# A change to a kernel

A Trainium2 kernel in raw Bass. Each change is traced through the code before it is run; then its result is given, and at the end why.

## The inputs

From the reference program:

~~~python
kernel_name = 'mk_prb_d1_jaxref_r8_8f213f'
~~~

The reference program's inputs, by name, type and shape:

~~~text
L0_attn_x: float32 [4, 1024, 128]
L0_attn_W_attn: float32 [384, 128]
L0_attn_W_proj: float32 [128, 128]
L0_attn_lora_attn_A: float32 [128, 64]
L0_attn_lora_attn_B: float32 [64, 384]
L0_attn_lora_proj_A: float32 [128, 64]
L0_attn_lora_proj_B: float32 [64, 128]
L0_attn_bn_gamma: float32 [384]
L0_attn_bn_beta: float32 [384]
L0_ffn_W_fc: float32 [512, 128]
L0_ffn_ln_w: float32 [512]
L0_ffn_ln_b: float32 [512]
L0_ffn_W_proj: float32 [128, 512]
~~~

## The kernel

This version passes the check below. Parts that the changes do not touch are left out, as marked.

~~~python
from contextlib import ExitStack
import concourse.bass as bass
from concourse import mybir
F32, F16, BF16 = mybir.dt.float32, mybir.dt.float16, mybir.dt.bfloat16
ALU = mybir.AluOpType
ACT = mybir.ActivationFunctionType
AXX = mybir.AxisListType.X
REDUCE_ABSMAX = bass.bass_isa.ReduceOp.absmax
P = 128
BATCH, T, C, R, H = 4, 1024, 128, 64, 512
TOKENS = BATCH * T
NT = TOKENS // P
GT = 4
NG = NT // GT
QT = T // P
HC = H // P
LN_EPS, BN_EPS, Q_EPS = 1e-5, 1e-5, 1e-6
XS = 16.0
# ... lines 19 to 21 left out
SLOTS = 2
MASKED = -float(2 ** 36)
ORDER = [0, 2, 4, 6, 7, 5, 3, 1]
# ... lines 25 to 30 stand in the diff
def block_kernel(nc, x_d, w_d, lora_d, out_d):
    x_v = x_d.rearrange("b (n p) c -> p (b n) c", p=P)
    out_v = out_d.rearrange("b (n p) c -> p (b n) c", p=P)
    with ExitStack() as ctx:
        def sb(name, shape, dt=F32):
            return ctx.enter_context(nc.sbuf_tensor(name, shape, dt))
        def sem(name):
            return ctx.enter_context(nc.semaphore(name))
        x_sb = sb("x_sb", [P, NT, C])
        w_sb = sb("w_sb", [P, W_COLS + N_COLS])
        lora_sb = sb("lora_sb", [R, L_END])
        ident = sb("ident", [P, P])
        ident_bf = sb("ident_bf", [P, P], BF16)
        mask_bf = sb("mask_bf", [P, P], BF16)
# ... lines 45 to 51 stand in the diff
        ln_tmp = sb("ln_tmp", [P, 3, NT])
        ln_nmean = sb("ln_nmean", [P, NT])
# ... lines 54 to 59 stand in the diff
        below = sb("below", [P, H], F16)
        wq_fc = sb("wq_fc", [P, H], F16)
        wq_pf = sb("wq_pf", [P, HC, C], F16)
        wq_pf32 = sb("wq_pf32", [P, HC, C])
        lnb_bc = sb("lnb_bc", [P, HC, P])
        lnw_abs = sb("lnw_abs", [P, 2])
        lnw_s = sb("lnw_s", [P, HC])
        ffn_scale = sb("ffn_scale", [P, 2])
        wm = sb("wm", [P, 3, C])
        wmT = sb("wmT", [P, 3 * C])
        woT = sb("woT", [P, C])
        two_proj = sb("two_proj", [P, C])
        gram = sb("gram", [P, C + 1])
# ... lines 73 to 77 left out
        amax = sb("amax", [P, 10])
        m_f = sb("m_f", [P, C + 1])
        u_f = sb("u_f", [P, C])
# ... lines 81 to 84 left out
        bias4 = sb("bias4", [P, GT, C])
        g_ring = sb("g_ring", [P, 2, GT, H])
# ... lines 87 to 91 left out
        z_hi = sb("z_hi", [P, 2, HC, GT * P], F16)
        z_lo = sb("z_lo", [P, 2, HC, GT * P], F16)
# ... lines 94 to 103 left out
        rowsum_s = sb("rowsum_s", [P, 4])
        rinv = sb("rinv", [P, 4])
        banks = ctx.enter_context(nc.psum_tensor("banks", [P, 8, 512], F32))
# ... lines 107 to 118 stand in the diff
        xn_act, xn_pool, xT_done, xhi_done, xlo_done, gram_done = (
# ... lines 120 to 125 stand in the diff
        zT_done, zhi_done, zlo_done, f_done, fout_done, fadd_done = (
            sem("zT_done"), sem("zhi_done"), sem("zlo_done"), sem("f_done"), sem("fout_done"), sem("fadd_done"))
        gram_cp, bn_z, bn_arg, bn_pow, bn_w, m_mm = (
            sem("gram_cp"), sem("bn_z"), sem("bn_arg"), sem("bn_pow"), sem("bn_w"), sem("m_mm"))
        m_abs, m_all, m_split, bias_done = sem("m_abs"), sem("m_all"), sem("m_split"), sem("bias_done")
        q_mm, qhi_done, qlo_done = sem("q_mm"), sem("qhi_done"), sem("qlo_done")
        u_mm, uhi_done, ulo_done, badd_done = sem("u_mm"), sem("uhi_done"), sem("ulo_done"), sem("badd_done")
# ... lines 133 to 138 left out
        def wait(eng, semaphore, value):
            if not isinstance(value, int) or value > 0:
                eng.wait_ge(semaphore, value)
        class Sequence:
            def __init__(self, eng, semaphore):
                self.eng, self.semaphore, self.count = eng, semaphore, 0
# ... lines 145 to 152 stand in the diff
        def tokens(n, k=1):
# ... lines 154 to 163 stand in the diff
                    sp.wait_ge(fin_done, QT * b + k + 1 + SLOTS)
                    sp.dma_start(out_v[:, row, :], x_sb[:, row, :]).then_inc(out_done, 16)
            sp.wait_ge(out_done, 16 * NT)
# ... lines 167 to 210 stand in the diff
                    pool.wait_ge(farg_done, 2 * g + half + 1)
                    seq.link(nc.gpsimd.tensor_tensor(f_r[:, u, 0, two], f_arg[:, u, 0, two], neg_half[:, 0:2], ALU.pow))
                    nc.gpsimd.tensor_tensor(f_r[:, u, 1, two], f_r[:, u, 0, two], f_arg[:, u, 1, two],
                                            ALU.mult).then_inc(fr_done, 1)
                    pool.wait_ge(fr_done, 2 * g + half + 1)
                    for t in range(2 * half, 2 if half == 0 else 3):
                        nc.gpsimd.tensor_scalar(g_ring[:, u, t, :], g_ring[:, u, t, :], f_r[:, u, 0, t:t + 1],
                                                f_r[:, u, 1, t:t + 1], ALU.mult, ALU.add).then_inc(z_pool, 1)
            def f_add(g):
                pool.wait_ge(fout_done, g + 1)
                rows = x_sb[:, GT * g:GT * (g + 1), :].rearrange("p t c -> p (t c)")
                nc.gpsimd.tensor_tensor(rows, rows, f_out[:, g % 2, :], ALU.add).then_inc(fadd_done, 1)
# ... lines 223 to 239 stand in the diff
            def exp_bias(b, k):
                n, par = QT * b + k, k % 2
                pool.wait_ge(max_done, n + 1)
                nc.gpsimd.tensor_tensor(nbias[:, par:par + 1], nmax[:, par:par + 1], amax[:, 8:9],
                                        ALU.mult).then_inc(nb_done, 1)
            def scale_sum(b, k):
                n, slot = QT * b + k, k % 4
# ... lines 247 to 258 left out
            with pool.Fori(0, BATCH - 1) as b:
                attend(b, False)
            attend(BATCH - 1, True)
# ... lines 262 to 311 stand in the diff
                nc.scalar.activation(g_ring[:, u, 3, :], g_ring[:, u, 3, :], ACT.Identity, bias=f_r[:, u, 1, 3:4],
# ... lines 313 to 342 stand in the diff
            with act.Fori(0, NG // 2) as p:
                for u in range(2):
                    g = 2 * p + u
                    act.wait_ge(q_mm, g + 1)
                    nc.scalar.activation(qT_hi[:, tokens(GT * g, GT)], banks[:, 5 + 2 * u, :], ACT.Identity,
                                         bias=amax[:, 9:10]).then_inc(qhi_done, 1)
                    act.wait_ge(u_mm, g + 1)
                    nc.scalar.activation(u_hi[:, bass.ds(GT * g, GT), :], banks[:, 6 - 6 * u, :], ACT.Copy).then_inc(uhi_done, 1)
            def exps(b, k):
                n, par, slot, width = QT * b + k, k % 2, k % 4, P * (ORDER[k] + 1)
# ... lines 353 to 384 left out
        def _(dve):
            seq = Sequence(dve, dve_seq)
            dve.sem_inc(qlo_done, SLOTS)
# ... lines 388 to 460 stand in the diff
            def f_stats(g, u):
                def stats(t):
                    dve.wait_ge(gelu_done, GT * g + t + 1)
                    seq.mark(nc.vector.bn_stats(fst[:, u, t, :], g_ring[:, u, t, :]))
                def aggregate(half):
                    for t in (2 * half, 2 * half + 1):
                        seq.mark(nc.vector.bn_aggr(f_mv[:, u, t, :], fst[:, u, t, :]))
                def arguments(half):
                    two = slice(2 * half, 2 * half + 2)
                    nc.vector.tensor_scalar(f_arg[:, u, 1, two], f_mv[:, u, two, 0], -1.0, None, ALU.mult)\
                        .then_inc(fneg_done, 1)
                    nc.vector.tensor_scalar(f_arg[:, u, 0, two], f_mv[:, u, two, 1], LN_EPS, None, ALU.add)\
                        .then_inc(farg_done, 1)
# ... lines 474 to 480 stand in the diff
                arguments(0)
                aggregate(1)
                seq.settle()
                arguments(1)
            F_STATS = 2 * GT
            def z_low(g, u):
# ... lines 487 to 497 stand in the diff
            seq.link(nc.vector.tensor_scalar(bn[:, 1, :], zb[:, :, C], 1.0 / (XS * TOKENS), None, ALU.mult))
            seq.link(nc.vector.tensor_tensor(bn[:, 2, :], bn[:, 1, :], bn[:, 1, :], ALU.mult))
            seq.link(nc.vector.scalar_tensor_tensor(bn[:, 3, :], bn[:, 0, :], 1.0 / (XS * XS * TOKENS), bn[:, 2, :],
# ... lines 501 to 506 stand in the diff
            seq.link(nc.vector.tensor_tensor(bn[:, 8, :], beta_c, bn[:, 7, :], ALU.subtract))
            seq.mark(nc.vector.tensor_tensor(bn[:, 9, 0:1], bn[:, 6, 0:1], bn[:, 6, 1:2], ALU.mult))
            nc.vector.tensor_tensor(bn[:, 10, 0:1], bn[:, 8, 0:1], bn[:, 6, 1:2], ALU.mult).then_inc(bn_w, 1)
            nc.vector.tensor_scalar(wv_scaled[:], wm[:, 2, :], bn[:, 6, 2:3], None, ALU.mult).then_inc(bn_w, 1)
# ... lines 511 to 527 stand in the diff
            seq.settle()
            seq.mark(nc.vector.reciprocal(amax[:, 6:8], amax[:, 4:6]))
            seq.mark(nc.vector.tensor_scalar(amax[:, 8:9], amax[:, 4:5], float(C) ** -0.5 / (XS * XS), None, ALU.mult))
# ... lines 531 to 535 left out
            seq.mark(nc.vector.tensor_copy(u_hi_w[:], u_f[:]))
            seq.mark(nc.vector.tensor_scalar(amax[:, 9:10], m_f[:, C:C + 1], XS, None, ALU.mult))
            seq.settle()
# ... lines 539 to 554 stand in the diff
                    g = 2 * p + u
                    dve.wait_ge(qhi_done, g + 1)
                    nc.vector.scalar_tensor_tensor(qT_lo[:, tokens(GT * g, GT)], banks[:, 5 + 2 * u, :], amax[:, 9:10],
                                                   qT_hi[:, tokens(GT * g, GT)], ALU.add, ALU.subtract).then_inc(qlo_done, 1)
# ... lines 559 to 562 left out
            def row_max(b, k):
                n, par = QT * b + k, k % 2
                dve.wait_ge(s_done, n + 1)
                nc.vector.tensor_reduce(
                    nmax[:, par:par + 1],
                    banks[:, 2 * par:2 * par + 2, :].rearrange("p a n -> p (a n)")[:, 0:P * (ORDER[k] + 1)],
                    axis=AXX, op=ALU.max, negate=True).then_inc(max_done, 1)
            def e_low(b, k):
                n, par = QT * b + k, k % 2
                dve.wait_ge(pv_done, n - 1 + SLOTS)
                for c in range(CHUNKS[k]):
                    j0, j1 = GT * c, min(GT * (c + 1), ORDER[k] + 1)
                    dve.wait_ge(ehi_done, BATCH_CHUNKS * b + CHUNK0[k] + c + 1)
                    nc.vector.scalar_tensor_tensor(eT_lo[:, par, j0:j1, :].rearrange("p j t -> p (j t)"),
                                                   banks[:, 5 + (CHUNK0[k] + c) % 2, 0:P * (j1 - j0)], ES,
                                                   eT_hi[:, par, j0:j1, :].rearrange("p j t -> p (j t)"),
                                                   ALU.mult, ALU.subtract).then_inc(elo_done, 1)
            def row_inverse(b, k):
                n, slot = QT * b + k, k % 4
                dve.wait_ge(sum_done, n + 1)
                seq.mark(nc.vector.reciprocal(rinv[:, slot:slot + 1], rowsum_s[:, slot:slot + 1]))
            def finish(b, k):
# ... lines 585 to 591 stand in the diff
            row_max(0, 0)
            row_max(0, 1)
            e_low(0, 0)
# ... lines 595 to 611 left out
            attend(BATCH - 1, True)
        @block.tensor
        def _(pe):
# ... lines 615 to 702 stand in the diff
            mm(banks[:, 7, 257:257 + C], bv_bc[:], two_proj[:], start=True, stop=False)
# ... lines 704 to 718 stand in the diff
                for u in range(2):
                    g = 2 * p + u
                    xs = tokens(GT * g, GT)
                    q_bank = banks[:, 5 + 2 * u, :]
                    pe.wait_ge(qlo_done, g - 1 + SLOTS)
                    pe.wait_ge(ulo_done, g - 1 + SLOTS)
# ... lines 725 to 727 left out
                    for t in range(GT):
                        n, to = GT * g + t, banks[:, 6 - 6 * u, tokens(t)]
                        mm(to, xT_hi[:, tokens(n)], u_hi_w[:], start=True, stop=False)
                        mm(to, xT_hi[:, tokens(n)], u_lo_w[:], start=False, stop=False)
                        last = mm(to, xT_lo[:, tokens(n)], u_hi_w[:], start=False, stop=True)
# ... lines 733 to 749 left out
            def transpose_probs(b, k):
                n, par = QT * b + k, k % 2
                pe.wait_ge(exp_done, n + 1 + SLOTS)
                for c in range(CHUNKS[k]):
                    chunk = CHUNK0[k] + c
                    pe.wait_ge(elo_done, BATCH_CHUNKS * b + chunk - 1 + SLOTS)
                    for j in range(GT * c, min(GT * (c + 1), ORDER[k] + 1)):
                        last = nc.tensor.transpose(banks[:, 5 + chunk % 2, tokens(j - GT * c)], e_ring[:, par, tokens(j)],
                                                   ident[:])
                    last.then_inc(eT_done, 1)
            def attend_values(b, k):
                n, par, blocks = QT * b + k, k % 2, ORDER[k] + 1
                pe.wait_ge(elo_done, BATCH_CHUNKS * b + CHUNK0[k] + CHUNKS[k] + SLOTS)
                pe.wait_ge(fin_done, n - 1 + SLOTS)
                to = banks[:, 4 + 3 * par, 0:C]
                for j in range(blocks):
                    vh = u_hi[:, bass.ds(QT * b + j, 1), :].rearrange("p o c -> p (o c)")
                    vl = u_lo[:, bass.ds(QT * b + j, 1), :].rearrange("p o c -> p (o c)")
                    mm(to, eT_hi[:, par, j, :], vh, start=(j == 0), stop=False)
# ... lines 769 to 774 stand in the diff
            def attend(b, last):
                for k in range(QT):
# ... lines 777 to 811 left out
~~~

## The check

Each version is built for the chip and then run in the instruction-level simulator with its race detector on. The run must end, and the outputs must be finite and agree with the reference within bounds. A version can fail by a data race, a semaphore race, a deadlock, NaN or inf, wrong values, a read of memory that it has not written, or a refusal by the build. The simulator fills memory that was never written with NaN and refuses most reads of bytes that still belong to an earlier tile. The race detector takes semaphore waits and drains, with what follows from them, as order. Queue order serves between TensorE's matmuls and transposes, except in the row-tile case below; on another engine it does not order a compute instruction's write after an earlier compute instruction's read, whatever the distance. It also counts as data races, when nothing orders them, two engines on one PSUM bank and 32-partition quadrant, reads included; two matmuls from different row tiles of one tiling mode into one bank and quadrant; and two Pool instructions in which different Q7 cores both read or both write the same 16 partitions, the cores being counted from each operand's start partition. A wait on an engine's compute instruction covers its earlier compute instructions. Most reads of SBUF or PSUM bytes last written under another tensor's name are refused, padding included.

## Change 1, to the kernel above

~~~diff
--- before.py
+++ after.py
@@ -25,6 +25,11 @@
 CHUNKS = [1 if i < GT else 2 for i in ORDER]
 CHUNK0 = [sum(CHUNKS[:k]) for k in range(QT)]
 BATCH_CHUNKS = sum(CHUNKS)
+LN_BLOCKS = [(0, 4), (4, 8), (8, 16), (16, 24), (24, 32)]
+LN_BLOCK_OF = [next(i for i, (a, b) in enumerate(LN_BLOCKS) if a <= GT * g < b) for g in range(NG)]
+XN_SLOTS = 4
+XT_BANKS = [5, 6]
+ZT_BANKS = [2, 3, 5, 6]
 W_FC, W_PF, W_QKV, W_QKVT, W_O, W_OT, W_COLS = 0, 512, 1024, 1408, 1792, 1920, 2048
 N_COLS = 2 * HC + 6
 L_AT, L_B, L_PAT, L_PB, L_END = 0, 128, 512, 640, 768
@@ -45,7 +50,7 @@
         ones = sb("ones", [P, P])
         az = sb("az", [R, 3, 3 * C])
         neg_half = sb("neg_half", [P, 2 * GT])
-        xn_ring = sb("xn_ring", [P, 2, GT, C + 1])
+        xn_ring = sb("xn_ring", [P, XN_SLOTS, GT, C + 1])
         xT_hi = sb("xT_hi", [P, TOKENS], F16)
         xT_lo = sb("xT_lo", [P, TOKENS], F16)
         ln_st = sb("ln_st", [P, NT, 6])
@@ -54,6 +59,8 @@
         ln_arg = sb("ln_arg", [P, NT])
         ln_r = sb("ln_r", [P, NT])
         ln_nb = sb("ln_nb", [P, NT])
+        table_in = sb("table_in", [P, 1])
+        table_out = sb("table_out", [P, 2])
         wabs = sb("wabs", [P, 2])
         thr = sb("thr", [P, 4])
         abs_junk = sb("abs_junk", [P, H])
@@ -107,12 +114,12 @@
         cols = w_sb[:, W_COLS:W_COLS + N_COLS]
         lnw_c, lnb_c = cols[:, 0:HC], cols[:, HC:2 * HC]
         gamma_c, beta_c = cols[:, 2 * HC:2 * HC + 3], cols[:, 2 * HC + 3:2 * HC + 6]
-        x_in = [sem(f"x_in{k}") for k in range(4)]
+        x_in = [sem(f"x_in{k}") for k in range(len(LN_BLOCKS))]
         wfc_in, w_in, lora_in = sem("wfc_in"), sem("w_in"), sem("lora_in")
         consts = sem("consts")
         dve_seq = sem("dve_seq")
         pool_seq = sem("pool_seq")
-        wabs_done, thr_sum = sem("wabs_done"), sem("thr_sum")
+        wabs_done, thr_sum, table_ready = sem("wabs_done"), sem("thr_sum"), sem("table_ready")
         wq_fc_done, wq_pf_done = sem("wq_fc_done"), sem("wq_pf_done")
         ln_stats_done, ln_nmean_done, fneg_done = sem("ln_stats_done"), sem("ln_nmean_done"), sem("fneg_done")
         ln_arg_done, ln_nb_done = sem("ln_arg_done"), sem("ln_nb_done")
@@ -120,6 +127,7 @@
             sem("xn_act"), sem("xn_pool"), sem("xT_done"), sem("xhi_done"), sem("xlo_done"), sem("gram_done"))
         prep_mm, prep_wm, woT_done, two_mm, two_done = (
             sem("prep_mm"), sem("prep_wm"), sem("woT_done"), sem("two_mm"), sem("two_done"))
+        pf32_done, lnb_done = sem("pf32_done"), sem("lnb_done")
         lnw_red, lnw_all, lnw_done = sem("lnw_red"), sem("lnw_all"), sem("lnw_done")
         h_done, gelu_done, farg_done = sem("h_done"), sem("gelu_done"), sem("farg_done")
         fr_done, z_pool, z_act = sem("fr_done"), sem("z_pool"), sem("z_act")
@@ -145,8 +153,8 @@
             def mark(self, instruction):
                 instruction.then_inc(self.semaphore, 1)
                 self.count = self.count + 1
-            def settle(self):
-                self.eng.wait_ge(self.semaphore, self.count)
+            def settle(self, running=0):
+                self.eng.wait_ge(self.semaphore, self.count - running)
             def link(self, instruction):
                 self.mark(instruction)
                 self.settle()
@@ -154,10 +162,11 @@
             return bass.ds(n * P, k * P)
         @block.sync
         def _(sp):
-            for k in range(4):
-                if k == 1:
+            for k, (first, end) in enumerate(LN_BLOCKS):
+                if k == 3:
                     sp.dma_start(w_sb[:, W_FC:W_PF], w_d[:, W_FC:W_PF]).then_inc(wfc_in, 16)
-                sp.dma_start(x_sb[:, 8 * k:8 * k + 8, :], x_v[:, 8 * k:8 * k + 8, :]).then_inc(x_in[k], 16)
+                sp.dma_start(x_sb[:, first:end, :], x_v[:, first:end, :]).then_inc(x_in[k], 16)
+            sp.dma_start(w_sb[:, W_PF:], w_d[:, W_PF:]).then_inc(w_in, 16)
             with sp.Fori(0, BATCH) as b:
                 for k in range(QT):
                     row = bass.ds(QT * b + ORDER[k], 1)
@@ -167,44 +176,49 @@
         @block.gpsimd
         def _(pool):
             seq = Sequence(pool, pool_seq)
-            nc.gpsimd.memset(ones[:], 1.0).then_inc(consts, 1)
+            pool.sem_inc(fadd_done, SLOTS)
+            nc.gpsimd.memset(table_in[:], 0.0).then_inc(table_ready, 1)
             seq.mark(nc.gpsimd.memset(neg_half[:], -0.5))
             seq.mark(nc.gpsimd.memset(ident[:], 0.0))
-            seq.mark(nc.gpsimd.memset(ident_bf[:], 0.0))
-            seq.mark(nc.gpsimd.memset(mask_bf[:], 0.0))
-            seq.mark(nc.gpsimd.memset(az[:], 0.0))
             seq.settle()
             nc.gpsimd.affine_select(out=ident[:], in_=ident[:], compare_op=ALU.not_equal, fill=1.0,
                                     base=0, pattern=[[-1, P]], channel_multiplier=1).then_inc(consts, 1)
             nc.gpsimd.memset(xn_ring[:, :, :, C:C + 1], 1.0).then_inc(consts, 1)
+            nc.gpsimd.memset(ones[:], 1.0).then_inc(consts, 1)
+            seq.mark(nc.gpsimd.memset(ident_bf[:], 0.0))
+            seq.mark(nc.gpsimd.memset(mask_bf[:], 0.0))
+            def ln_norm(k):
+                first, end = LN_BLOCKS[k]
+                block_tiles = slice(first, end)
+                pool.wait_ge(ln_arg_done, k + 1)
+                seq.link(nc.gpsimd.tensor_tensor(ln_r[:, block_tiles], ln_arg[:, block_tiles], neg_half[:, 0:end - first], ALU.pow))
+                nc.gpsimd.tensor_tensor(ln_nb[:, block_tiles], ln_nmean[:, block_tiles], ln_r[:, block_tiles],
+                                        ALU.mult).then_inc(ln_nb_done, 1)
+                pool.wait_ge(ln_nb_done, k + 1)
+                for g in range(first // GT, end // GT):
+                    wait(pool, gram_done, g + 1 - XN_SLOTS)
+                    n = GT * g + GT - 1
+                    nc.gpsimd.tensor_scalar(xn_ring[:, g % XN_SLOTS, GT - 1, 0:C], x_sb[:, n, :], ln_r[:, n:n + 1],
+                                            ln_nb[:, n:n + 1], ALU.mult, ALU.add).then_inc(xn_pool, 1)
+            ln_norm(0)
+            ln_norm(1)
+            seq.mark(nc.gpsimd.memset(az[:], 0.0))
+            ln_norm(2)
+            seq.settle()
+            pool.wait_ge(lora_in, 16)
+            for m in range(3):
+                spread = az[:, m, :].rearrange("r (i three) -> r i three", three=3)[:, :, m]
+                nc.gpsimd.tensor_copy(spread, lora_sb[:, L_AT:L_AT + C]).then_inc(consts, 1)
+            ln_norm(3)
+            pool.wait_ge(lnw_red, 1)
+            nc.gpsimd.partition_all_reduce(lnw_abs[:, 1:2], lnw_abs[:, 0:1], P, REDUCE_ABSMAX).then_inc(lnw_all, 1)
+            ln_norm(4)
             nc.gpsimd.affine_select(out=ident_bf[:], in_=ident_bf[:], compare_op=ALU.not_equal, fill=1.0,
                                     base=0, pattern=[[-1, P]], channel_multiplier=1).then_inc(consts, 1)
             nc.gpsimd.affine_select(out=mask_bf[:], in_=mask_bf[:], compare_op=ALU.is_ge, fill=MASKED,
                                     base=0, pattern=[[-1, P]], channel_multiplier=1).then_inc(consts, 1)
-            pool.wait_ge(lora_in, 16)
-            for m in range(3):
-                spread = az[:, m, :].rearrange("r (i three) -> r i three", three=3)[:, :, m]
-                nc.gpsimd.tensor_copy(spread, lora_sb[:, L_AT:L_AT + C]).then_inc(consts, 1)
-            def ln_norm(p):
-                eight = slice(8 * p, 8 * p + 8)
-                pool.wait_ge(ln_arg_done, p + 1)
-                seq.link(nc.gpsimd.tensor_tensor(ln_r[:, eight], ln_arg[:, eight], neg_half[:], ALU.pow))
-                nc.gpsimd.tensor_tensor(ln_nb[:, eight], ln_nmean[:, eight], ln_r[:, eight],
-                                        ALU.mult).then_inc(ln_nb_done, 1)
-                pool.wait_ge(ln_nb_done, p + 1)
-                for u in range(2):
-                    g = 2 * p + u
-                    wait(pool, gram_done, g - 1)
-                    for t in range(2, GT):
-                        n = GT * g + t
-                        nc.gpsimd.tensor_scalar(xn_ring[:, u, t, 0:C], x_sb[:, n, :], ln_r[:, n:n + 1],
-                                                ln_nb[:, n:n + 1], ALU.mult, ALU.add).then_inc(xn_pool, 1)
-            ln_norm(0)
-            ln_norm(1)
-            ln_norm(2)
-            pool.wait_ge(lnw_red, 1)
-            nc.gpsimd.partition_all_reduce(lnw_abs[:, 1:2], lnw_abs[:, 0:1], P, REDUCE_ABSMAX).then_inc(lnw_all, 1)
-            ln_norm(3)
+            pool.wait_ge(w_in, 16)
+            nc.gpsimd.tensor_copy(lnb_bc[:], lnb_c.unsqueeze(2).broadcast_to([P, HC, P])).then_inc(lnb_done, 1)
             def normalise(g, u):
                 for half in range(2):
                     two = slice(2 * half, 2 * half + 2)
@@ -223,17 +237,19 @@
             for g in range(NG):
                 normalise(g, g % 2)
                 if g == 0:
+                    pool.wait_ge(wq_pf_done, 1)
+                    nc.gpsimd.tensor_copy(wq_pf32[:], wq_pf[:]).then_inc(pf32_done, 1)
                     pool.wait_ge(bn_arg, 1)
                     nc.gpsimd.tensor_tensor(bn[:, 5, :], bn[:, 4, :], neg_half[:, 0:3], ALU.pow).then_inc(bn_pow, 1)
-                if g == 2:
-                    pool.wait_ge(m_abs, 1)
+                if g == 3:
+                    pool.wait_ge(m_abs, 2)
                     nc.gpsimd.partition_all_reduce(amax[:, 2:4], amax[:, 0:2], P, REDUCE_ABSMAX).then_inc(m_all, 1)
-                if g >= 2:
-                    f_add(g - 2)
-            f_add(NG - 2)
-            f_add(NG - 1)
+                if g >= 3:
+                    f_add(g - 3)
+            for g in range(NG - 3, NG):
+                f_add(g)
             with pool.Fori(0, NG) as g:
-                pool.wait_ge(fadd_done, g + 1)
+                pool.wait_ge(fadd_done, g + 1 + SLOTS)
                 pool.wait_ge(bias_done, GT)
                 nc.gpsimd.tensor_tensor(x_sb[:, bass.ds(GT * g, GT), :], x_sb[:, bass.ds(GT * g, GT), :], bias4[:],
                                         ALU.add).then_inc(badd_done, 1)
@@ -262,50 +278,64 @@
         @block.scalar
         def _(act):
             act.dma_start(lora_sb[:], lora_d[:, :]).then_inc(lora_in, 16)
-            act.dma_start(w_sb[:, W_PF:], w_d[:, W_PF:]).then_inc(w_in, 16)
             act.sem_inc(exp_done, SLOTS)
-            act.wait_ge(wfc_in, 16)
-            nc.scalar.activation(abs_junk[:], w_sb[:, W_FC:W_FC + H], ACT.Abs, accum_out=wabs[:, 0:1]).then_inc(wabs_done, 1)
-            act.wait_ge(w_in, 16)
-            act.wait_ge(wabs_done, 1)
-            nc.scalar.activation(abs_junk[:], w_sb[:, W_PF:W_PF + H], ACT.Abs, accum_out=wabs[:, 1:2]).then_inc(wabs_done, 1)
-            def ln_norm(g, u):
-                act.wait_ge(ln_nb_done, g // 2 + 1)
-                wait(act, gram_done, g - 1)
-                for t in range(2):
+            act.wait_ge(table_ready, 1)
+            nc.scalar.activation(table_out[:, 0:1], table_in[:], ACT.Gelu).then_inc(table_ready, 1)
+            def weight_sum(k, col, arrived):
+                act.wait_ge(arrived, 16)
+                wait(act, wabs_done, k)
+                nc.scalar.activation(abs_junk[:], w_sb[:, col:col + H], ACT.Abs, accum_out=wabs[:, k:k + 1]).then_inc(wabs_done, 1)
+            def ln_norm(g):
+                act.wait_ge(ln_nb_done, LN_BLOCK_OF[g] + 1)
+                wait(act, gram_done, g + 1 - XN_SLOTS)
+                for t in range(GT - 1):
                     n = GT * g + t
-                    nc.scalar.activation(xn_ring[:, u, t, 0:C], x_sb[:, n, :], ACT.Identity,
+                    nc.scalar.activation(xn_ring[:, g % XN_SLOTS, t, 0:C], x_sb[:, n, :], ACT.Identity,
                                          bias=ln_nb[:, n:n + 1], scale=ln_r[:, n:n + 1]).then_inc(xn_act, 1)
-            def x_hi(g, u):
+            def x_hi(g):
                 act.wait_ge(xT_done, g + 1)
-                nc.scalar.activation(xT_hi[:, tokens(GT * g, GT)], banks[:, 5 + u, :], ACT.Copy).then_inc(xhi_done, 1)
-            ln_norm(0, 0)
-            for g in range(1, NG):
-                ln_norm(g, g % 2)
-                x_hi(g - 1, (g - 1) % 2)
-                if g == 4:
-                    act.wait_ge(prep_mm, 3)
-                    nc.scalar.activation(wmT[:], banks[:, 0, 0:3 * C], ACT.Copy).then_inc(prep_wm, 1)
-                    nc.scalar.activation(wm[:].rearrange("p j c -> p (j c)"), banks[:, 1, 0:3 * C], ACT.Copy).then_inc(prep_wm, 1)
-                    nc.scalar.activation(woT[:], banks[:, 2, 0:C], ACT.Copy).then_inc(woT_done, 1)
-            x_hi(NG - 1, 1)
+                nc.scalar.activation(xT_hi[:, tokens(GT * g, GT)], banks[:, XT_BANKS[g % 2], :], ACT.Copy).then_inc(xhi_done, 1)
+            def gelu(g, u, t):
+                act.wait_ge(h_done, GT * g + t + 1)
+                if t == 0:
+                    wait(act, zT_done, HC * (g - 1))
+                nc.scalar.activation(g_ring[:, u, t, :], banks[:, t % 2, :], ACT.Gelu, scale=1.0 / XS).then_inc(gelu_done, 1)
+            ln_norm(0)
+            ln_norm(1)
+            x_hi(0)
+            ln_norm(2)
+            x_hi(1)
+            weight_sum(0, W_FC, wfc_in)
+            ln_norm(3)
+            x_hi(2)
+            ln_norm(4)
+            x_hi(3)
+            weight_sum(1, W_PF, w_in)
+            ln_norm(5)
+            x_hi(4)
+            act.wait_ge(prep_mm, 2)
+            nc.scalar.activation(wmT[:], banks[:, 2, 0:3 * C], ACT.Copy).then_inc(prep_wm, 1)
+            nc.scalar.activation(woT[:], banks[:, 3, 0:C], ACT.Copy).then_inc(woT_done, 1)
+            ln_norm(6)
+            x_hi(5)
+            ln_norm(7)
+            gelu(0, 0, 0)
+            x_hi(6)
+            gelu(0, 0, 1)
+            x_hi(7)
+            gelu(0, 0, 2)
+            gelu(0, 0, 3)
+            act.wait_ge(prep_mm, 3)
+            nc.scalar.activation(wm[:].rearrange("p j c -> p (j c)"), banks[:, 4, 0:3 * C], ACT.Copy).then_inc(prep_wm, 1)
             act.wait_ge(two_mm, 1)
-            nc.scalar.activation(two_proj[:], banks[:, 4, 0:C], ACT.Copy).then_inc(two_done, 1)
-            def gelus(g, u):
-                for t in range(GT):
-                    n = GT * g + t
-                    act.wait_ge(h_done, n + 1)
-                    if t == 0:
-                        wait(act, zT_done, HC * (g - 1))
-                    nc.scalar.activation(g_ring[:, u, t, :], banks[:, t % 2, :], ACT.Gelu,
-                                         scale=1.0 / XS).then_inc(gelu_done, 1)
+            nc.scalar.activation(two_proj[:], banks[:, 3, 0:C], ACT.Copy).then_inc(two_done, 1)
             def z_high(g, u):
                 for c in range(HC):
                     act.wait_ge(zT_done, HC * g + c + 1)
                     if c == 0:
                         wait(act, f_done, g - 1)
                         act.wait_ge(lnw_done, 1)
-                    nc.scalar.activation(z_hi[:, u, c, :], banks[:, 2 + c % 2, :], ACT.Copy,
+                    nc.scalar.activation(z_hi[:, u, c, :], banks[:, ZT_BANKS[c], :], ACT.Copy,
                                          scale=lnw_s[:, c:c + 1]).then_inc(zhi_done, 1)
             def z_norm(g, u):
                 act.wait_ge(fr_done, 2 * g + 2)
@@ -313,30 +343,30 @@
                                      scale=f_r[:, u, 0, 3:4]).then_inc(z_act, 1)
             def f_scaled(g, u):
                 act.wait_ge(f_done, g + 1)
-                wait(act, fadd_done, g - 1)
+                act.wait_ge(fadd_done, g - 1 + SLOTS)
                 nc.scalar.activation(f_out[:, u, :], banks[:, 4, :], ACT.Copy, scale=ffn_scale[:, 0:1]).then_inc(fout_done, 1)
-            gelus(0, 0)
+            def ffn_step(g, u):
+                gelu(g, u, 0)
+                gelu(g, u, 1)
+                if not isinstance(g, int) or g >= 3:
+                    f_scaled(g - 3, 1 - u)
+                gelu(g, u, 2)
+                gelu(g, u, 3)
+                z_high(g - 1, 1 - u)
+                z_norm(g, u)
             z_norm(0, 0)
-            gelus(1, 1)
-            z_high(0, 0)
-            z_norm(1, 1)
-            gelus(2, 0)
-            z_high(1, 1)
-            z_norm(2, 0)
+            ffn_step(1, 1)
+            ffn_step(2, 0)
             act.wait_ge(m_mm, 1)
             for t in range(GT):
                 nc.scalar.activation(bias4[:, t, :], banks[:, 7, 257:257 + C], ACT.Copy).then_inc(bias_done, 1)
-            f_scaled(0, 0)
-            def ffn_step(g, u):
-                gelus(g, u)
-                z_high(g - 1, 1 - u)
-                z_norm(g, u)
-                f_scaled(g - 2, u)
             with act.Fori(1, 3) as p:
                 ffn_step(2 * p + 1, 1)
                 ffn_step(2 * p + 2, 0)
             ffn_step(7, 1)
+            f_scaled(5, 1)
             z_high(7, 1)
+            nc.scalar.activation(table_out[:, 1:2], table_in[:], ACT.Exp).then_inc(table_ready, 1)
             f_scaled(6, 0)
             f_scaled(7, 1)
             act.wait_ge(m_split, 1)
@@ -388,73 +418,67 @@
             dve.sem_inc(ulo_done, SLOTS)
             dve.sem_inc(fin_done, SLOTS)
             dve.sem_inc(elo_done, SLOTS)
-            def ln_stats(p, step):
-                for n in (8 * p + 2 * step, 8 * p + 2 * step + 1):
-                    nc.vector.bn_stats(ln_st[:, n, :], x_sb[:, n, :]).then_inc(ln_stats_done, 1)
-            def ln_moments(p, step):
-                eight = slice(8 * p, 8 * p + 8)
-                diff, total, mean2 = ln_tmp[:, 0, eight], ln_tmp[:, 1, eight], ln_tmp[:, 2, eight]
+            def ln_stats(n):
+                nc.vector.bn_stats(ln_st[:, n, :], x_sb[:, n, :]).then_inc(ln_stats_done, 1)
+            def ln_moments(k, step):
+                first, end = LN_BLOCKS[k]
+                at = slice(first, end)
+                diff, total, mean2 = ln_tmp[:, 0, at], ln_tmp[:, 1, at], ln_tmp[:, 2, at]
                 if step == 0:
-                    dve.wait_ge(ln_stats_done, 8 * (p + 1))
-                    seq.mark(nc.vector.tensor_tensor(diff, ln_st[:, eight, 1], ln_st[:, eight, 4], ALU.subtract))
-                    seq.mark(nc.vector.tensor_tensor(total, ln_st[:, eight, 2], ln_st[:, eight, 5], ALU.add))
-                    seq.mark(nc.vector.tensor_tensor(mean2, ln_st[:, eight, 1], ln_st[:, eight, 4], ALU.add))
+                    dve.wait_ge(ln_stats_done, end)
+                    seq.mark(nc.vector.tensor_tensor(diff, ln_st[:, at, 1], ln_st[:, at, 4], ALU.subtract))
+                    seq.mark(nc.vector.tensor_tensor(total, ln_st[:, at, 2], ln_st[:, at, 5], ALU.add))
+                    seq.mark(nc.vector.tensor_tensor(mean2, ln_st[:, at, 1], ln_st[:, at, 4], ALU.add))
                 if step == 1:
                     seq.settle()
                     seq.mark(nc.vector.tensor_tensor(diff, diff, diff, ALU.mult))
-                    nc.vector.tensor_scalar(ln_nmean[:, eight], mean2, -0.5, None, ALU.mult).then_inc(ln_nmean_done, 1)
+                    nc.vector.tensor_scalar(ln_nmean[:, at], mean2, -0.5, None, ALU.mult).then_inc(ln_nmean_done, 1)
                 if step == 2:
                     seq.settle()
                     seq.mark(nc.vector.scalar_tensor_tensor(total, diff, C / 4.0, total, ALU.mult, ALU.add))
                 if step == 3:
                     seq.settle()
-                    nc.vector.tensor_scalar(ln_arg[:, eight], total, 1.0 / (C * XS * XS), LN_EPS / (XS * XS),
+                    nc.vector.tensor_scalar(ln_arg[:, at], total, 1.0 / (C * XS * XS), LN_EPS / (XS * XS),
                                             ALU.mult, ALU.add).then_inc(ln_arg_done, 1)
             def x_low(g):
                 dve.wait_ge(xhi_done, g + 1)
-                nc.vector.tensor_tensor(xT_lo[:, tokens(GT * g, GT)], banks[:, 5 + g % 2, :],
+                nc.vector.tensor_tensor(xT_lo[:, tokens(GT * g, GT)], banks[:, XT_BANKS[g % 2], :],
                                         xT_hi[:, tokens(GT * g, GT)], ALU.subtract).then_inc(xlo_done, 1)
             def threshold(k):
                 dve.wait_ge(thr_sum, k + 1)
-                seq.link(nc.vector.tensor_scalar(thr[:, 2 * k:2 * k + 1], banks[:, 4 - k, 0:1], 0.5 / (H * C), 0.5 * Q_EPS,
+                seq.link(nc.vector.tensor_scalar(thr[:, 2 * k:2 * k + 1], banks[:, 4 - 2 * k, 0:1], 0.5 / (H * C), 0.5 * Q_EPS,
                                                  ALU.mult, ALU.add))
                 seq.link(nc.vector.tensor_scalar(thr[:, 2 * k + 1:2 * k + 2], thr[:, 2 * k:2 * k + 1], -1.0, None, ALU.mult))
             def quantise(k, src, dst):
                 seq.link(nc.vector.tensor_scalar(below[:], src, thr[:, 2 * k + 1:2 * k + 2], None, ALU.is_lt))
                 return nc.vector.scalar_tensor_tensor(dst, src, thr[:, 2 * k:2 * k + 1], below[:], ALU.is_gt, ALU.subtract)
-            for p in range(4):
-                dve.wait_ge(x_in[p], 16)
+            for k, (first, end) in enumerate(LN_BLOCKS):
+                dve.wait_ge(x_in[k], 16)
+                for n in range(first, end):
+                    ln_stats(n)
                 for step in range(4):
-                    ln_stats(p, step)
-                    if p > 1:
-                        ln_moments(p - 1, step)
-                if p == 0:
-                    for step in range(4):
-                        ln_moments(0, step)
-                if p == 1:
+                    ln_moments(k, step)
+                if k == 2:
+                    x_low(0)
+                    x_low(1)
                     threshold(0)
                     quantise(0, w_sb[:, W_FC:W_FC + H], wq_fc[:]).then_inc(wq_fc_done, 1)
+                if k == 3:
+                    x_low(2)
                     dve.wait_ge(w_in, 16)
                     nc.vector.tensor_reduce(lnw_abs[:, 0:1], lnw_c, axis=AXX, op=ALU.max,
                                             apply_absolute_value=True).then_inc(lnw_red, 1)
-                if p >= 2:
-                    x_low(2 * p - 4)
-                    x_low(2 * p - 3)
-            for step in range(4):
-                ln_moments(3, step)
+            x_low(3)
+            x_low(4)
             threshold(1)
-            seq.mark(quantise(1, w_sb[:, W_PF:W_PF + H], wq_pf32[:].rearrange("p k c -> p (k c)")))
-            x_low(4)
-            seq.settle()
-            nc.vector.tensor_copy(wq_pf[:], wq_pf32[:]).then_inc(wq_pf_done, 1)
+            quantise(1, w_sb[:, W_PF:W_PF + H], wq_pf[:].rearrange("p k c -> p (k c)")).then_inc(wq_pf_done, 1)
+            x_low(5)
             dve.wait_ge(lnw_all, 1)
             seq.link(nc.vector.tensor_scalar(ffn_scale[:, 0:1], lnw_abs[:, 1:2], 1.0 / ZS, 1e-30, ALU.mult, ALU.max))
             seq.mark(nc.vector.reciprocal(ffn_scale[:, 1:2], ffn_scale[:, 0:1]))
-            x_low(5)
+            x_low(6)
             seq.settle()
             nc.vector.tensor_scalar(lnw_s[:], lnw_c, ffn_scale[:, 1:2], None, ALU.mult).then_inc(lnw_done, 1)
-            seq.mark(nc.vector.tensor_copy(lnb_bc[:], lnb_c.unsqueeze(2).broadcast_to([P, HC, P])))
-            x_low(6)
             x_low(7)
             dve.wait_ge(gram_done, NG)
             nc.vector.tensor_copy(gram[:], banks[:, 7, 0:C + 1]).then_inc(gram_cp, 1)
@@ -474,7 +498,7 @@
                 stats(0)
                 stats(1)
                 stats(2)
-                seq.settle()
+                seq.settle(1)
                 stats(3)
                 aggregate(0)
                 seq.settle()
@@ -487,11 +511,12 @@
                 wait(dve, f_done, g - 1)
                 for c in range(HC):
                     dve.wait_ge(zhi_done, HC * g + c + 1)
-                    nc.vector.scalar_tensor_tensor(z_lo[:, u, c, :], banks[:, 2 + c % 2, :], lnw_s[:, c:c + 1],
+                    nc.vector.scalar_tensor_tensor(z_lo[:, u, c, :], banks[:, ZT_BANKS[c], :], lnw_s[:, c:c + 1],
                                                    z_hi[:, u, c, :], ALU.mult, ALU.subtract).then_inc(zlo_done, 1)
             f_stats(0, 0)
             dve.wait_ge(bn_z, 1)
-            zb = banks[:, 5, 0:3 * (C + 1)].rearrange("p (j c) -> p j c", j=3)
+            dve.wait_ge(prep_wm, 2)
+            zb = banks[:, 7, 0:3 * (C + 1)].rearrange("p (j c) -> p j c", j=3)
             for j in range(3):
                 seq.link(nc.vector.tensor_tensor_reduce(out=bn_prod[:], in0=zb[:, j, 0:C], in1=wm[:, j, :], scale=1.0, scalar=0.0,
                                                         op0=ALU.mult, op1=ALU.add, accum_out=bn[:, 0, j:j + 1]))
@@ -501,6 +526,7 @@
                                                     ALU.mult, ALU.subtract))
             nc.vector.tensor_scalar(bn[:, 4, :], bn[:, 3, :], 0.0, BN_EPS, ALU.max, ALU.add).then_inc(bn_arg, 1)
             f_stats(1, 1)
+            z_low(0, 0)
             dve.wait_ge(bn_pow, 1)
             seq.link(nc.vector.tensor_tensor(bn[:, 6, :], gamma_c, bn[:, 5, :], ALU.mult))
             seq.link(nc.vector.tensor_tensor(bn[:, 7, :], bn[:, 1, :], bn[:, 6, :], ALU.mult))
@@ -511,17 +537,24 @@
             nc.vector.tensor_copy(bv_bc[:], bn[:, 8, 2:3].broadcast_to([P, P])).then_inc(bn_w, 1)
             seq.settle()
             nc.vector.tensor_scalar(wq_scaled[:], wm[:, 0, :], bn[:, 9, 0:1], None, ALU.mult).then_inc(bn_w, 1)
-            z_low(0, 0)
+            f_stats(2, 0)
+            z_low(1, 1)
             dve.wait_ge(m_mm, 1)
             seq.mark(nc.vector.tensor_copy(m_f[:], banks[:, 7, 0:C + 1]))
             seq.mark(nc.vector.tensor_copy(u_f[:], banks[:, 7, C + 1:2 * C + 1]))
             seq.settle()
-            seq.mark(nc.vector.tensor_reduce(amax[:, 0:1], m_f[:], axis=AXX, op=ALU.max, apply_absolute_value=True))
-            seq.mark(nc.vector.tensor_reduce(amax[:, 1:2], u_f[:], axis=AXX, op=ALU.max, apply_absolute_value=True))
-            seq.settle()
-            nc.vector.tensor_copy(amax[:, 0:2], amax[:, 0:2]).then_inc(m_abs, 1)
-            f_stats(2, 0)
-            z_low(1, 1)
+            nc.vector.tensor_reduce(amax[:, 0:1], m_f[:], axis=AXX, op=ALU.max, apply_absolute_value=True).then_inc(m_abs, 1)
+            nc.vector.tensor_reduce(amax[:, 1:2], u_f[:], axis=AXX, op=ALU.max, apply_absolute_value=True).then_inc(m_abs, 1)
+            start = seq.count
+            with dve.Fori(1, 3) as p:
+                seq.count = start + 2 * F_STATS * (p - 1)
+                f_stats(2 * p + 1, 1)
+                z_low(2 * p, 0)
+                f_stats(2 * p + 2, 0)
+                z_low(2 * p + 1, 1)
+            seq.count = start + 4 * F_STATS
+            f_stats(7, 1)
+            z_low(6, 0)
             dve.wait_ge(m_all, 1)
             seq.mark(nc.vector.tensor_scalar(amax[:, 4:5], amax[:, 2:3], 1.0, 1.0 / MS, ALU.max, ALU.mult))
             seq.mark(nc.vector.tensor_scalar(amax[:, 5:6], amax[:, 3:4], 1e-30, 1.0 / MS, ALU.max, ALU.mult))
@@ -539,16 +572,6 @@
             seq.mark(nc.vector.tensor_scalar(amax[:, 7:8], amax[:, 7:8], XS * ES, None, ALU.mult))
             seq.link(nc.vector.tensor_tensor(m_lo[:], m_f[:, 0:C], m_hi[:], ALU.subtract))
             nc.vector.tensor_tensor(u_lo_w[:], u_f[:], u_hi_w[:], ALU.subtract).then_inc(m_split, 1)
-            start = seq.count
-            with dve.Fori(1, 3) as p:
-                seq.count = start + 2 * F_STATS * (p - 1)
-                f_stats(2 * p + 1, 1)
-                z_low(2 * p, 0)
-                f_stats(2 * p + 2, 0)
-                z_low(2 * p + 1, 1)
-            seq.count = start + 4 * F_STATS
-            f_stats(7, 1)
-            z_low(6, 0)
             z_low(7, 1)
             with dve.Fori(0, NG // 2) as p:
                 for u in range(2):
@@ -585,7 +608,7 @@
                 n, slot = QT * b + k, k % 4
                 seq.settle()
                 dve.wait_ge(pv_done, n + 1 + SLOTS)
-                dve.wait_ge(badd_done, NG)
+                dve.wait_ge(badd_done, 2 * (b + 1))
                 row = x_sb[:, bass.ds(QT * b + ORDER[k], 1), :].rearrange("p o c -> p (o c)")
                 nc.vector.scalar_tensor_tensor(row, banks[:, 4 + 3 * (k % 2), 0:C], rinv[:, slot:slot + 1], row,
                                                ALU.mult, ALU.add).then_inc(fin_done, 1)
@@ -615,88 +638,92 @@
             mm = nc.tensor.matmul
             pe.sem_inc(eT_done, SLOTS)
             pe.sem_inc(pv_done, SLOTS)
-            pe.wait_ge(consts, 1)
-            pe.wait_ge(wabs_done, 1)
-            mm(banks[:, 4, 0:1], ones[:], wabs[:, 0:1], start=True, stop=True).then_inc(thr_sum, 1)
-            def ln_products(g, u, first):
-                pe.wait_ge(xn_act, 2 * (g + 1))
-                pe.wait_ge(xn_pool, 2 * (g + 1))
+            def ln_products(g):
+                slot = g % XN_SLOTS
+                pe.wait_ge(xn_act, (GT - 1) * (g + 1))
+                pe.wait_ge(xn_pool, g + 1)
                 wait(pe, xlo_done, g - 1)
                 for t in range(GT):
-                    last = nc.tensor.transpose(banks[:, 5 + u, tokens(t)], xn_ring[:, u, t, 0:C], ident[:])
+                    last = nc.tensor.transpose(banks[:, XT_BANKS[g % 2], tokens(t)], xn_ring[:, slot, t, 0:C], ident[:])
                 last.then_inc(xT_done, 1)
                 for t in range(GT):
-                    last = mm(banks[:, 7, 0:C + 1], xn_ring[:, u, t, 0:C], xn_ring[:, u, t, :], start=(first and t == 0),
-                              stop=(isinstance(g, int) and g == NG - 1 and t == GT - 1))
+                    last = mm(banks[:, 7, 0:C + 1], xn_ring[:, slot, t, 0:C], xn_ring[:, slot, t, :],
+                              start=(g == 0 and t == 0), stop=(g == NG - 1 and t == GT - 1))
                 last.then_inc(gram_done, 1)
-            pe.wait_ge(w_in, 16)
-            pe.wait_ge(consts, 8)
-            pe.wait_ge(lora_in, 16)
-            for m in range(3):
-                mm(banks[:, 0, 0:3 * C], lora_sb[:, L_B + C * m:L_B + C * (m + 1)], az[:, m, :], start=(m == 0), stop=False)
-            mm(banks[:, 0, 0:3 * C], ident[:], w_sb[:, W_QKVT:W_QKVT + 3 * C], start=False, stop=True).then_inc(prep_mm, 1)
-            for j in range(3):
-                to = banks[:, 1, C * j:C * (j + 1)]
-                for m in range(3):
-                    mm(to, az[:, m, C * j:C * (j + 1)], lora_sb[:, L_B + C * m:L_B + C * (m + 1)], start=(m == 0), stop=False)
-                last = mm(to, ident[:], w_sb[:, W_QKV + C * j:W_QKV + C * (j + 1)], start=False, stop=True)
-            last.then_inc(prep_mm, 1)
-            mm(banks[:, 2, 0:C], lora_sb[:, L_PB:L_PB + C], lora_sb[:, L_PAT:L_PAT + C], start=True, stop=False)
-            mm(banks[:, 2, 0:C], ident[:], w_sb[:, W_OT:W_OT + C], start=False, stop=True).then_inc(prep_mm, 1)
-            pe.wait_ge(wabs_done, 2)
-            mm(banks[:, 3, 0:1], ones[:], wabs[:, 1:2], start=True, stop=True).then_inc(thr_sum, 1)
-            for g in range(NG):
-                ln_products(g, g % 2, g == 0)
-            pe.wait_ge(woT_done, 1)
-            pe.wait_ge(wq_fc_done, 1)
-            mm(banks[:, 4, 0:C], w_sb[:, W_O:W_O + C], woT[:], start=True, stop=True).then_inc(two_mm, 1)
-            pe.wait_ge(wq_fc_done, 1)
-            def ffn_up(g):
-                for t in range(GT):
+            def ffn_up(g, tiles):
+                for t in tiles:
                     n = GT * g + t
                     wait(pe, gelu_done, n - 1)
                     mm(banks[:, t % 2, :], xT_hi[:, tokens(n)], wq_fc[:], start=True, stop=False)
                     mm(banks[:, t % 2, :], xT_lo[:, tokens(n)], wq_fc[:], start=False, stop=True).then_inc(h_done, 1)
-            def z_transposes(g, u, chunks):
-                for c in chunks:
-                    if c == 0:
-                        pe.wait_ge(z_pool, 3 * (g + 1))
-                        pe.wait_ge(z_act, g + 1)
-                    wait(pe, zlo_done, HC * g + c - 1)
+            pe.wait_ge(consts, 3)
+            ln_products(0)
+            ln_products(1)
+            ln_products(2)
+            pe.wait_ge(wabs_done, 1)
+            mm(banks[:, 4, 0:1], ones[:], wabs[:, 0:1], start=True, stop=True).then_inc(thr_sum, 1)
+            ln_products(3)
+            ln_products(4)
+            pe.wait_ge(w_in, 16)
+            pe.wait_ge(lora_in, 16)
+            pe.wait_ge(consts, 6)
+            for m in range(3):
+                mm(banks[:, 2, 0:3 * C], lora_sb[:, L_B + C * m:L_B + C * (m + 1)], az[:, m, :], start=(m == 0), stop=False)
+            mm(banks[:, 2, 0:3 * C], ident[:], w_sb[:, W_QKVT:W_QKVT + 3 * C], start=False, stop=True).then_inc(prep_mm, 1)
+            mm(banks[:, 3, 0:C], lora_sb[:, L_PB:L_PB + C], lora_sb[:, L_PAT:L_PAT + C], start=True, stop=False)
+            mm(banks[:, 3, 0:C], ident[:], w_sb[:, W_OT:W_OT + C], start=False, stop=True).then_inc(prep_mm, 1)
+            ln_products(5)
+            pe.wait_ge(wabs_done, 2)
+            pe.wait_ge(prep_wm, 1)
+            mm(banks[:, 2, 0:1], ones[:], wabs[:, 1:2], start=True, stop=True).then_inc(thr_sum, 1)
+            ln_products(6)
+            pe.wait_ge(wq_fc_done, 1)
+            ffn_up(0, (0, 1))
+            ln_products(7)
+            for j in range(3):
+                last = nc.tensor.transpose(banks[:, 4, tokens(j)], wmT[:, tokens(j)], ident[:])
+            last.then_inc(prep_mm, 1)
+            ffn_up(0, (2, 3))
+            pe.wait_ge(woT_done, 1)
+            mm(banks[:, 3, 0:C], w_sb[:, W_O:W_O + C], woT[:], start=True, stop=True).then_inc(two_mm, 1)
+            ffn_up(1, (0, 1))
+            pe.wait_ge(gram_cp, 1)
+            for j in range(3):
+                last = mm(banks[:, 7, (C + 1) * j:(C + 1) * (j + 1)], wmT[:, C * j:C * (j + 1)], gram[:], start=True, stop=True)
+            last.then_inc(bn_z, 1)
+            pe.wait_ge(xlo_done, NG)
+            def z_transposes(g, u):
+                pe.wait_ge(z_pool, 3 * (g + 1))
+                pe.wait_ge(z_act, g + 1)
+                for c in range(HC):
+                    wait(pe, zlo_done, HC * (g - 1) + c + 1)
                     for t in range(GT):
-                        last = nc.tensor.transpose(banks[:, 2 + c % 2, tokens(t)], g_ring[:, u, t, tokens(c)], ident[:])
+                        last = nc.tensor.transpose(banks[:, ZT_BANKS[c], tokens(t)], g_ring[:, u, t, tokens(c)], ident[:])
                     last.then_inc(zT_done, 1)
-            def ffn_down(g, u, tiles):
-                for t in tiles:
-                    if t == 0:
-                        pe.wait_ge(zlo_done, HC * (g + 1))
-                        wait(pe, fout_done, g)
+            def ffn_down(g, u):
+                pe.wait_ge(zlo_done, HC * (g + 1))
+                wait(pe, fout_done, g)
+                for t in range(GT):
                     for c in range(HC):
                         mm(banks[:, 4, tokens(t)], z_hi[:, u, c, tokens(t)], wq_pf[:, c, :], start=(c == 0), stop=False)
                         last = mm(banks[:, 4, tokens(t)], z_lo[:, u, c, tokens(t)], wq_pf[:, c, :],
                                   start=False, stop=(c == HC - 1))
-                    if t == GT - 1:
-                        last.then_inc(f_done, 1)
+                last.then_inc(f_done, 1)
             def ffn_step(g, u):
-                ffn_up(g)
-                z_transposes(g - 1, 1 - u, (0, 1))
-                ffn_down(g - 2, u, (0, 1))
-                z_transposes(g - 1, 1 - u, (2,))
-                ffn_down(g - 2, u, (2,))
-                z_transposes(g - 1, 1 - u, (3,))
-                ffn_down(g - 2, u, (3,))
-            pe.wait_ge(xlo_done, NG)
+                ffn_up(g, (2, 3))
+                z_transposes(g - 1, 1 - u)
+                ffn_up(g + 1, (0, 1))
+                ffn_down(g - 2, u)
+            ffn_up(1, (2, 3))
+            pe.wait_ge(two_done, 1)
             pe.wait_ge(prep_wm, 2)
-            ffn_up(0)
-            pe.wait_ge(gram_cp, 1)
-            for j in range(3):
-                last = mm(banks[:, 5, (C + 1) * j:(C + 1) * (j + 1)], wmT[:, C * j:C * (j + 1)], gram[:], start=True, stop=True)
-            last.then_inc(bn_z, 1)
-            ffn_up(1)
-            pe.wait_ge(two_done, 1)
             pe.wait_ge(wq_pf_done, 1)
-            z_transposes(0, 0, range(HC))
+            z_transposes(0, 0)
+            ffn_up(2, (0, 1))
+            ffn_step(2, 0)
             pe.wait_ge(bn_w, 4)
+            pe.wait_ge(pf32_done, 1)
+            pe.wait_ge(lnb_done, 1)
             mm(banks[:, 7, 0:C], wq_scaled[:], wm[:, 1, :], start=True, stop=True)
             mm(banks[:, 7, C:C + 1], wm[:, 1, :], bn[:, 10, 0:1], start=True, stop=True)
             mm(banks[:, 7, C + 1:2 * C + 1], wv_scaled[:], two_proj[:], start=True, stop=True)
@@ -704,15 +731,15 @@
             for c in range(HC):
                 last = mm(banks[:, 7, 257:257 + C], lnb_bc[:, c, :], wq_pf32[:, c, :], start=False, stop=(c == HC - 1))
             last.then_inc(m_mm, 1)
-            ffn_step(2, 0)
             with pe.Fori(1, 3) as p:
                 ffn_step(2 * p + 1, 1)
                 ffn_step(2 * p + 2, 0)
-            ffn_step(7, 1)
-            z_transposes(7, 1, (0, 1))
-            ffn_down(6, 0, range(GT))
-            z_transposes(7, 1, (2, 3))
-            ffn_down(7, 1, range(GT))
+            ffn_up(7, (2, 3))
+            z_transposes(6, 0)
+            ffn_down(5, 1)
+            z_transposes(7, 1)
+            ffn_down(6, 0)
+            ffn_down(7, 1)
             pe.wait_ge(m_split, 1)
             pe.wait_ge(bias_done, GT)
             with pe.Fori(0, NG // 2) as p:
@@ -769,6 +796,7 @@
                     mm(to, eT_hi[:, par, j, :], vl, start=False, stop=False)
                     last = mm(to, eT_lo[:, par, j, :], vh, start=False, stop=(j == blocks - 1))
                 last.then_inc(pv_done, 1)
+            pe.wait_ge(consts, 8)
             scores(0, 0)
             scores(0, 1)
             transpose_probs(0, 0)
~~~

### Trace

1. Hunks in order.
- Constants: `LN_BLOCKS` (4, 4, 8, 8, 8 tiles), `LN_BLOCK_OF` = [0,1,2,2,3,3,4,4], `XN_SLOTS` 4, `XT_BANKS` [5,6], `ZT_BANKS` [2,3,5,6].
- `xn_ring` gets 4 slots; new `table_in`, `table_out`.
- Semaphores: five `x_in`, `table_ready`, `pf32_done`, `lnb_done`; `settle(running)`.
- SP: five x loads, `wfc_in` before block 3, `w_in` last.
- Pool: `fadd_done` pre-incremented by 2, `consts` reordered, `ln_norm` per block, `lnb_bc` and `wq_pf32` copies, `m_abs` 2, `f_add(g - 3)`.
- ACT: two table activations, three tiles per `ln_norm`, `wmT` from bank 2, `woT` and `two_proj` from bank 3, `wm` from bank 4.
- DVE: thresholds from banks 4 and 2, `quantise` into F16 `wq_pf`, `settle(1)`, `zb` in bank 7, FFN loop moved up, `badd_done` 2(b+1).
- PE: reordered prologue, `ffn_up(g, tiles)`, bank 7 reused, `consts` waits 3, 6, 8.

2. `consts`, all on Pool: `ident` 1, ones column of `xn_ring` 2, `ones` 3, `az` copies 4 to 6, `ident_bf` 7, `mask_bf` 8. PE waits 3, 6, 8 before the matching reads. The `seq.link` in `ln_norm(0)` covers the bf16 memsets; `seq.settle()` covers the `az` memset.

3. `xn_ring`. g=4 writes slot 0 after `gram_done` ≥ 1, g=7 slot 3 after ≥ 4. PE waits `xn_act` 3(g+1), `xn_pool` g+1; at g=7 that is 24 and 8, the totals. `ln_nmean` is incremented at step 1, before `ln_arg` on DVE, so `ln_arg_done` covers it.

4. Can the prologue lock? DVE at k=2 needs `thr_sum` 1; PE issues it after `ln_products(2)`, which needs `xlo_done` 1 (just before in DVE order) and `ln_nb_done` 3. `weight_sum(0)` follows `x_hi(1)`. `ln_products(6)` needs `xlo_done` 5 and `ln_nb_done` 5, from `x_low(4)` and block 4, neither needing `thr_sum` 2. Pool's `ln_norm(4)` waits `gram_done` 3 and 4, given early. No cycle forms.

5. Does `ffn_up(0, (0, 1))` read `xT_lo` ordered? `wait(pe, xlo_done, 5)` in `ln_products(6)` covers group 0, and group 1 likewise. Later groups follow `pe.wait_ge(xlo_done, NG)`.

6. Bank 4. DVE's `threshold(0)` read is linked before `wq_fc_done`, which PE waits for before the `wm` transposes. ACT reads it after `prep_mm` 3. `ffn_down(0)` comes after `pe.wait_ge(prep_wm, 2)`.

7. Bank 2. `wmT` copy after `prep_mm` 2; PE's threshold matmul waits `prep_wm` 1; DVE reads after `thr_sum` 2; `z_transposes(0, 0)` follows `wq_pf_done`. Three hand-overs, each with a wait.

8. Bank 3. `woT` copy gives `woT_done`, PE waits, writes, `two_mm`, ACT copies, `two_done` before `z_transposes(0, 0)`. Banks 5 and 6 pass to z use after `xlo_done` 8; each `x_low` itself waits `xhi_done`.

9. Bank 7. Gram, DVE copy, `gram_cp`, three single matmuls over 387 columns, `bn_z`, DVE reads, `bn_w` 4, the m matmuls, `m_mm`. Then two readers:
- ACT: `act.wait_ge(m_mm, 1)`, four `activation(bias4[:, t, :], banks[:, 7, 257:257 + C], ...)`.
- DVE: `dve.wait_ge(m_mm, 1)`, `tensor_copy(m_f[:], banks[:, 7, 0:C + 1])` and the `u_f` copy.
The Trainium skill, PSUM — Partial Sum Buffer, states that two engines on one bank and quadrant collide, reads and disjoint columns included. Is there an order between these readers?

10. How the passing code orders them. There DVE copies first, then runs `f_stats(2, 0)`, whose `farg_done` leads to Pool's `fr_done` 6, which ACT's `z_norm(2, 0)` waits for before the `bias4` copies. `farg_done` is incremented by DVE compute instructions after the copies, so the wait covers the copies and the chain is complete.

11. After the change DVE runs `f_stats(2, 0)`, `z_low(1, 1)`, and only then the `m_mm` wait and the copies. ACT's `ffn_step(2, 0)` ends in `z_norm(2, 0)`, whose `fr_done` 6 descends from `f_stats(2, 0)`, now earlier than the copies. So ACT's reads are not after DVE's. The reverse: DVE's last waits are `zhi_done` 8, from `z_high(1, 1)`, which precedes the `bias4` copies, and `m_mm`. `m_mm` comes after PE's `ffn_step(2, 0)`, whose waits are `gelu_done` up to 12, `z_act` 2, `zlo_done` 4, `bn_w`, `pf32_done`, `lnb_done`; none descends from `bias_done`. Both engines are released by the same increment and read bank 7 on all 128 partitions with nothing between them.

12. Is that point reached? ACT `gelu(1, 1, 0..3)` needs `h_done` 5 to 8, from `ffn_up(1, ...)`; `z_high(0)` needs `zT_done` 1 to 4, from `z_transposes(0, 0)` needing `z_pool` 3 and `z_act` 1. DVE: `f_stats(1, 1)`, `z_low(0, 0)`, `bn_pow` from Pool at g=0. PE `ffn_up(3, (0, 1))` waits `gelu_done` 11 and 12, given in ACT's `ffn_step(2, 0)`. `z_norm(2, 0)` needs only DVE's `f_stats(2, 0)` and Pool, whose g=2 trip has no `f_add`. Both waits on `m_mm` are met.

13. Earlier hazards on the neighbours. `table_ready`: Pool gives 1, ACT waits 1, then ACT adds; ACT's increments follow its own wait. `table_out` columns 0 and 1 are distinct. `abs_junk` rewrite waits `wabs_done` 1. `below` in `quantise(1)` is rewritten after `threshold(1)`'s links, which cover the earlier reader on DVE. `settle(1)` after three marks waits for `stats(0)` and `stats(1)`, what `aggregate(0)` reads; the next `settle()` covers tiles 2 and 3.

14. `fadd_done` starts at 2 by `sem_inc`. `f_scaled(0)` waits 1, `f_scaled(1)` waits 2, `f_scaled(2)` waits 3, meaning `f_add(0)`, the last reader of slot 0; `f_scaled(7)` waits 8, `f_add(5)`. Pool's loop waits g+3, up to 10 = 2 + 8. Those waits fall after step 11 in ACT's order.

15. Later places. `z_transposes(g)` chunk c waits `zlo_done` 4(g−1)+c+1, the previous reader of that bank. `finish` for batch b needs groups 2b, 2b+1: `badd_done` 2(b+1). The q loop's first use of banks 5 and 6 follows `ffn_down(7, 1)` with `zlo_done` 32. The users of `m_all` results in lines 531 to 535 are left out.

16. Weighing. The prologue counts, banks 2 to 6 and the rings close. The one fault found is step 11: ACT's `bias4` copies and DVE's `m_f`/`u_f` copies read PSUM bank 7 with no semaphore path either way, on every schedule, and step 12 shows the run gets there. The forecast is a data race of the PSUM bank kind.

Verdict before the run: it fails with a data race (chance of passing: 6 in 100).

### Result

The version failed with a data race.

~~~text
PsumBankConflict: PSUM bank conflict (core 0): Activation READ(banks) and the earlier DVE READ(banks) both use PSUM bank 7, partitions 0-31, and nothing orders them: the earlier instruction is DVE instruction #152 and engine Activation is only synchronized with DVE instructions through #146.
Prior Instruction I-1226 : DVE TensorCopy out=[dt.float32@u_f_set:[[128, 128], [1, 128]]] in=[dt.float32@banks_set+3713:[[4096, 128], [1, 128]]]  update:S[dve_seq]++1
Current Instruction I-615 : ACT Activation wait:S[m_mm]>=1 out=[dt.float32@bias4_set:[[512, 128], [1, 128]]] in=[dt.float32@banks_set+3841:[[4096, 128], [1, 128]], 0, 1, 0] func=ActivationFunctionType.Copy  update:S[bias_done]++1
~~~

## Trying a fix

Step 11 found this. DVE #152, I-1226, is the u_f copy, marked on dve_seq; ACT I-615 is the first bias4 copy, behind m_mm only and synchronized with DVE through #146. ACT must also wait for m_abs, whose two reductions follow the settled copies.

~~~diff
--- before.py
+++ after.py
@@ -359,4 +359,5 @@
             ffn_step(2, 0)
             act.wait_ge(m_mm, 1)
+            act.wait_ge(m_abs, 2)
             for t in range(GT):
                 nc.scalar.activation(bias4[:, t, :], banks[:, 7, 257:257 + C], ACT.Copy).then_inc(bias_done, 1)
~~~

m_abs reaches 2 only after seq.settle() has covered both DVE reads of bank 7, so the bias4 reads come later. Before that point DVE needs gelu_done 12 and zhi_done 8, both given by ffn_step(2, 0), and m_mm, which does not depend on bias_done; no cycle forms. Pool's own wait for m_abs is unaffected. The remaining risk is a second fault hidden by this one, likely in the moved prologue or the left-out attention lines. Chance of passing: 84 in 100.

The patched version passed the check.

The run confirms that the added wait clears the conflict and that the simulated run ends with agreeing outputs; the patched version was not run on a chip. The patch cures the fault. It gives up the overlap of ACT's `bias4` copies with DVE's `m_f`/`u_f` copies and the two reductions. "ACT must also wait for m_abs" is too strong: DVE waiting for `bias_done` 4 ahead of its copies would also order the readers. With the wait on ACT, a count of 1 is enough, since both reductions follow the `seq.settle()`.

## Why change 1 failed

By the check, and by the Trainium skill, PSUM — Partial Sum Buffer, two engines on one bank and quadrant collide, reads and disjoint columns included. Before the change, the copies and a `seq.settle()` stood ahead of `f_stats(2, 0)`, whose results `z_norm(2, 0)` awaits before ACT's `bias4` copies. The change puts `f_stats(2, 0)` ahead of the copies, so that wait no longer covers them. By that page a chip is harmed when the reads overlap: `PSUM_COLLISION`, status 1004, and mostly wrong data read.

The trace in hindsight. Steps 9 to 11 decided it, and their conclusions hold. Step 11's wait list for `ffn_step(2, 0)` omits `z_pool` 6 from `z_transposes(1, 1)`, which has no path from `bias_done` either, and counts in `bn_w`, `pf32_done` and `lnb_done`, whose waits stand after that call. Step 7 says three hand-overs of bank 2 but lists four, each with a wait. The result confirms step 12, that the point is reached. The patched version differs only in one added wait before the `bias4` copies, which supports the closings in steps 2 to 8 and 13 to 15 for the simulator. Step 15 left the `m_all` users in lines 531 to 535 open, and the verdict did not rest on them.

To carry over. When a change reorders one engine's stream, list every PSUM bank and quadrant that this engine and another both access, reads included. Check that a wait chain still runs from one access to the other, whichever comes first, since disjoint columns of one bank and quadrant still collide.
